# A change to a kernel

A Trainium2 kernel in Tile for eight cores. Each change is traced through the code before it is run; then its result is given, and at the end why.

## The inputs

From the reference program:

~~~python
kernel_name = 'mk_flamingo_gated_d1_seqx_r4_21e41c'
~~~

The reference program's inputs, by name, type and shape, before any split over the cores:

~~~text
x: bfloat16 [8, 256, 512]
ctx_2048: bfloat16 [8, 256, 512]
g_xattn: bfloat16 [1]
g_ffn: bfloat16 [1]
L0_ffn_norm_w: bfloat16 [512]
L0_ffn_gate_w: bfloat16 [16, 512]
L0_ffn_gate_b: bfloat16 [16]
L0_ffn_w1: bfloat16 [16, 1024, 512]
L0_ffn_b1: bfloat16 [16, 1024]
L0_ffn_w2: bfloat16 [16, 512, 512]
L0_ffn_b2: bfloat16 [16, 512]
~~~

## The kernel

This version passes the check below. Lines that stand in the diff are not repeated here, as marked.

~~~python
from concourse import bass, mybir
import concourse.tile as tile
BF = mybir.dt.bfloat16
F32 = mybir.dt.float32
I32 = mybir.dt.int32
U32 = mybir.dt.uint32
ALU = mybir.AluOpType
ACT = mybir.ActivationFunctionType
AX = mybir.AxisListType
GROUP = [list(range(8))]
SILU_CAP = 11.914 / (1.0 + 2.718281828459045 ** -11.914)
def input_shard_spec():
    e8 = ("core_a", "core_b", "hbm")
    return {
        "x": (e8, None, None),
        "ctx_2048": (e8, None, None),
        "L0_ffn_w1": (e8, None, None),
        "L0_ffn_b1": (e8, None),
        "L0_ffn_w2": (e8, None, None),
    }
def kernel(tc, ins, outs):
    nc = tc.nc
# ... lines 23 to 30 stand in the diff
        tc.sbuf_pool(name="wstage", bufs=1) as wsp,
        tc.sbuf_pool(name="moe", bufs=2) as mp,
        tc.psum_pool(name="psmm", bufs=5) as pmm,
        tc.psum_pool(name="pstr", bufs=2) as ptr,
        tc.psum_pool(name="pssm", bufs=1) as psm,
    ):
        x_sb = cp.tile([128, 2, 512], BF, name="x_sb")
        c_sb = cp.tile([128, 2, 512], BF, name="c_sb")
        nc.sync.dma_start(out=x_sb[:], in_=x[0].rearrange("(p b) f -> p b f", b=2))
        nc.scalar.dma_start(out=c_sb[:], in_=ctx[0].rearrange("(p b) f -> p b f", b=2))
# ... lines 41 to 52 stand in the diff
        nc.sync.dma_start(out=b2s[:], in_=b2[:, :])
# ... lines 54 to 98 stand in the diff
        vt = cp.tile([128, 4, 256], BF, name="vt")
        pvt = ptr.tile([128, 1024], BF, name="ptr")
# ... lines 101 to 143 stand in the diff
            nc.tensor.transpose(psmall[:, 16 + k * 16 : 32 + k * 16], gw[:, k * 128 : k * 128 + 128], ident[0:16, 0:16])
# ... lines 145 to 211 stand in the diff
            for k in range(4):
                pw = ptr.tile([128, 1024], BF, name="ptr")
# ... lines 214 to 348 stand in the diff
~~~

## The check

Each version is built for the chip and then run in the instruction-level simulator with its race detector on. The run must end, and the outputs must be finite and agree with the reference within bounds. A version can fail by a data race, a semaphore race, a deadlock, NaN or inf, wrong values, a read of memory that it has not written, or a refusal by the build. The simulator fills memory that was never written with NaN and refuses most reads of bytes that still belong to an earlier tile. Tile gives a tile its slot at its first write; tiles of one tag take their slots in the order in which the code first writes them, while other ready work may be reordered; a deadlock over slots is found when the kernel is built. The race detector takes semaphore waits and drains, with what follows from them, as order. Queue order serves between TensorE's matmuls and transposes, except in the row-tile case below; on another engine it does not order a compute instruction's write after an earlier compute instruction's read, whatever the distance. It also counts as data races, when nothing orders them, two engines on one PSUM bank and 32-partition quadrant, reads included; two matmuls from different row tiles of one tiling mode into one bank and quadrant; and two Pool instructions in which different Q7 cores both read or both write the same 16 partitions, the cores being counted from each operand's start partition. A wait on an engine's compute instruction covers its earlier compute instructions. Most reads of SBUF or PSUM bytes last written under another tensor's name are refused, padding included.

## Change 1, to the kernel above

~~~diff
--- before.py
+++ after.py
@@ -23,8 +23,11 @@
     x, ctx = ins["x"], ins["ctx_2048"]
     w1, w2, b1, b2 = ins["L0_ffn_w1"], ins["L0_ffn_w2"], ins["L0_ffn_b1"], ins["L0_ffn_b2"]
     out = outs[0]
-    t_all = nc.dram_tensor("t_all", [2048, 512], BF)
-    dacc = nc.dram_tensor("dacc", [2176, 512], BF)
+    NT = 1024
+    DUMP = 128
+    t_all = [nc.dram_tensor(f"t_all{b}", [NT, 512], BF) for b in range(2)]
+    dacc = [nc.dram_tensor(f"dacc{b}", [NT + DUMP, 512], BF) for b in range(2)]
+    PE = mybir.EngineType.PE
     with (
         tc.sbuf_pool(name="const", bufs=1) as cp,
         tc.sbuf_pool(name="work", bufs=2) as wp,
@@ -41,12 +44,12 @@
         gx = cp.tile([128, 2], BF, name="gx")
         nc.sync.dma_start(out=gx[:, 0:1], in_=ins["g_xattn"][:].unsqueeze(0).to_broadcast([128, 1]))
         nc.sync.dma_start(out=gx[:, 1:2], in_=ins["g_ffn"][:].unsqueeze(0).to_broadcast([128, 1]))
+        nw4 = cp.tile([4, 128], BF, name="nw4")
+        nc.sync.dma_start(out=nw4[:], in_=ins["L0_ffn_norm_w"][:].rearrange("(k p) -> k p", p=128))
         gw = cp.tile([16, 512], BF, name="gw")
         nc.sync.dma_start(out=gw[:], in_=ins["L0_ffn_gate_w"][:, :])
         gb = cp.tile([1, 16], BF, name="gb")
         nc.sync.dma_start(out=gb[:], in_=ins["L0_ffn_gate_b"][:].unsqueeze(0))
-        nw4 = cp.tile([4, 128], BF, name="nw4")
-        nc.sync.dma_start(out=nw4[:], in_=ins["L0_ffn_norm_w"][:].rearrange("(k p) -> k p", p=128))
         b1r = cp.tile([8, 256], BF, name="b1r")
         nc.sync.dma_start(out=b1r[:], in_=b1[:, :].rearrange("e (c q) -> (e c) q", q=256))
         b2s = cp.tile([16, 512], BF, name="b2s")
@@ -54,45 +57,45 @@
         w1s = wsp.tile([128, 2, 4, 1024], BF, name="w1s")
         w2s = wsp.tile([128, 2, 4, 512], BF, name="w2s")
         for e in range(2):
-            nc.scalar.dma_start(out=w1s[:, e], in_=w1[e].rearrange("(c p t) h -> p c (t h)", p=128, t=2))
-        for e in range(2):
+            nc.sync.dma_start(out=w1s[:, e], in_=w1[e].rearrange("(c p t) h -> p c (t h)", p=128, t=2))
             nc.sync.dma_start(out=w2s[:, e], in_=w2[e].rearrange("(q p) i -> p q i", p=128))
-        zero = cp.tile([128, 8704], BF, name="zero")
-        nc.vector.memset(zero[:], 0.0)
-        nc.sync.dma_start(out=dacc[:, :].rearrange("(p a) f -> p (a f)", p=128), in_=zero[:])
+        onesb = cp.tile([128, 128], BF, name="onesb")
+        nc.vector.memset(onesb[:], 1.0)
+        mhalf = cp.tile([128, 4], F32, name="mhalf")
+        nc.vector.memset(mhalf[:], -0.5)
         ident = cp.tile([128, 128], BF, name="ident")
-        onesb = cp.tile([128, 128], BF, name="onesb")
         tri = cp.tile([128, 128], BF, name="tri")
-        nc.vector.memset(onesb[:], 1.0)
         nc.gpsimd.affine_select(out=ident[:], in_=onesb[:], pattern=[[-1, 128]], compare_op=ALU.is_equal, fill=0.0, base=0, channel_multiplier=1)
         nc.gpsimd.affine_select(out=tri[:], in_=onesb[:], pattern=[[1, 128]], compare_op=ALU.is_gt, fill=0.0, base=0, channel_multiplier=-1)
         iota = cp.tile([128, 128], BF, name="iota")
         nc.gpsimd.iota(iota[:], pattern=[[1, 128]], base=0, channel_multiplier=0, allow_small_or_imprecise_dtypes=True)
-        cval = cp.tile([128, 2, 2, 8, 2], F32, name="cval")
-        nc.gpsimd.iota(cval[:, 0], pattern=[[0, 2], [256, 8], [0, 2]], base=-4096, channel_multiplier=0, allow_small_or_imprecise_dtypes=True)
-        nc.gpsimd.iota(cval[:, 1], pattern=[[0, 2], [0, 8], [1, 2]], base=0, channel_multiplier=2, allow_small_or_imprecise_dtypes=True)
+        hio = cp.tile([128, 8], F32, name="hio")
+        nc.gpsimd.iota(hio[:], pattern=[[128, 8]], base=-4096, channel_multiplier=0, allow_small_or_imprecise_dtypes=True)
+        vals = cp.tile([128, 2, 2, 8, 3], BF, name="vals")
+        for b in range(2):
+            nc.gpsimd.iota(vals[:, b, :, :, 0], pattern=[[0, 2], [128, 8]], base=-2048, channel_multiplier=0, allow_small_or_imprecise_dtypes=True)
+            nc.gpsimd.iota(vals[:, b, :, :, 1], pattern=[[0, 2], [0, 8]], base=0, channel_multiplier=1, allow_small_or_imprecise_dtypes=True)
         dump = cp.tile([128, 1], F32, name="dump")
-        nc.gpsimd.iota(dump[:], pattern=[[0, 1]], base=2048, channel_multiplier=1, allow_small_or_imprecise_dtypes=True)
-        mhalf = cp.tile([128, 2], F32, name="mhalf")
-        nc.vector.memset(mhalf[:], -0.5)
-        epsc = cp.tile([128, 1], F32, name="epsc")
-        nc.vector.memset(epsc[:], 1e-5)
+        nc.gpsimd.iota(dump[:], pattern=[[0, 1]], base=NT, channel_multiplier=1, allow_small_or_imprecise_dtypes=True)
+        thr = cp.tile([1, 4, 4], F32, name="thr")
+        nc.gpsimd.iota(thr[:], pattern=[[0, 4], [128, 4]], base=0, channel_multiplier=0, allow_small_or_imprecise_dtypes=True)
+        zero = cp.tile([128, 512], BF, name="zero")
+        nc.gpsimd.memset(zero[:], 0.0)
+        for b in range(2):
+            nc.sync.dma_start(out=dacc[b][:, :].rearrange("(p a) f -> p a f", p=128), in_=zero[:].unsqueeze(1).to_broadcast([128, (NT + DUMP) // 128, 512]))
         th = cp.tile([128, 2], F32, name="th")
         nc.scalar.activation(out=th[:], in_=gx[:], func=ACT.Tanh)
         thh = cp.tile([128, 1], F32, name="thh")
-        nc.vector.tensor_scalar(out=thh[:], in0=th[:, 0:1], scalar1=0.5, scalar2=None, op0=ALU.mult)
-        def mean_rstd(src, tag):
-            st = wp.tile([128, 2, 6], F32, name="st" + tag)
-            mv = wp.tile([128, 2, 2], F32, name="mv" + tag)
-            for b in range(2):
-                nc.vector.bn_stats(out=st[:, b], in_=src[:, b])
-                nc.vector.bn_aggr(out=mv[:, b], in_=st[:, b])
-            ve = wp.tile([128, 2], F32, name="ve" + tag)
-            nc.vector.tensor_scalar(out=ve[:], in0=mv[:, :, 1], scalar1=1e-5, scalar2=None, op0=ALU.add)
-            rs = wp.tile([128, 2], F32, name="rs" + tag)
-            nc.gpsimd.tensor_tensor(out=rs[:], in0=ve[:], in1=mhalf[:], op=ALU.pow)
-            return mv, rs
-        mvx, rsx = mean_rstd(x_sb, "x")
+        nc.scalar.activation(out=thh[:], in_=th[:, 0:1], func=ACT.Copy, scale=0.5)
+        st = wp.tile([128, 2, 6], F32, name="stx")
+        mvx = wp.tile([128, 2, 2], F32, name="mvx")
+        for b in range(2):
+            nc.vector.bn_stats(out=st[:, b], in_=x_sb[:, b])
+            nc.vector.bn_aggr(out=mvx[:, b], in_=st[:, b])
+        rsx = wp.tile([128, 2], F32, name="rsx")
+        vex = wp.tile([128, 2], F32, name="vex")
+        nc.vector.tensor_scalar(out=vex[:], in0=mvx[:, :, 1], scalar1=1e-5, scalar2=None, op0=ALU.add)
+        nc.gpsimd.tensor_tensor(out=rsx[:], in0=vex[:], in1=mhalf[:, 0:2], op=ALU.pow)
         q_sb = cp.tile([128, 2, 512], BF, name="q_sb")
         for b in range(2):
             nc.vector.tensor_scalar(out=q_sb[:, b], in0=x_sb[:, b], scalar1=mvx[:, b, 0:1], scalar2=rsx[:, b : b + 1], op0=ALU.subtract, op1=ALU.mult)
@@ -101,43 +104,39 @@
         for i in range(4):
             for b in range(2):
                 nc.tensor.transpose(pvt[:, i * 256 + b * 128 : i * 256 + b * 128 + 128], c_sb[:, b, i * 128 : i * 128 + 128], ident[:])
-        nc.vector.tensor_copy(out=vt[:].rearrange("p a b -> p (a b)"), in_=pvt[:])
+        nc.scalar.activation(out=vt[:].rearrange("p a b -> p (a b)"), in_=pvt[:], func=ACT.Copy)
         sv = cp.tile([128, 2], F32, name="sv")
         junk = cp.tile([128, 512], BF, name="junk")
         xs = cp.tile([128, 2, 512], F32, name="xs")
         svt = cp.tile([128, 2], F32, name="svt")
         for b in range(2):
             nc.scalar.activation(out=junk[:], in_=c_sb[:, b], func=ACT.Copy, accum_out=sv[:, b : b + 1])
-            nc.vector.tensor_tensor(out=svt[:, b : b + 1], in0=sv[:, b : b + 1], in1=thh[:], op=ALU.mult)
-            nc.vector.tensor_scalar(out=xs[:, b], in0=x_sb[:, b], scalar1=svt[:, b : b + 1], scalar2=None, op0=ALU.add)
         s_sb = cp.tile([128, 4, 512], BF, name="s_sb")
         for i in range(4):
             ps = pmm.tile([128, 512], F32, name="mm")
             for b in range(2):
                 nc.tensor.matmul(ps[:], lhsT=q_sb[:, b, i * 128 : i * 128 + 128], rhs=c_sb[:, b], start=b == 0, stop=b == 1)
             nc.scalar.activation(out=s_sb[:, i], in_=ps[:], func=ACT.Tanh, scale=1.0 / 32.0)
+        nc.vector.tensor_tensor(out=svt[:], in0=sv[:], in1=thh[:].to_broadcast([128, 2]), op=ALU.mult)
+        for b in range(2):
+            nc.vector.tensor_scalar(out=xs[:, b], in0=x_sb[:, b], scalar1=svt[:, b : b + 1], scalar2=None, op0=ALU.add)
         x1 = cp.tile([128, 2, 512], F32, name="x1")
+        st1 = wp.tile([128, 2, 6], F32, name="st1")
+        mv1 = wp.tile([128, 2, 2], F32, name="mv1")
+        vv = wp.tile([128, 2, 2], F32, name="vv")
+        rr = wp.tile([128, 2, 2], F32, name="rr")
+        t_sb = cp.tile([128, 2, 512], BF, name="t_sb")
         for b in range(2):
             po = pmm.tile([128, 512], F32, name="mm")
             for i in range(4):
                 nc.tensor.matmul(po[:], lhsT=vt[:, i, b * 128 : b * 128 + 128], rhs=s_sb[:, i], start=i == 0, stop=i == 3)
             nc.vector.scalar_tensor_tensor(out=x1[:, b], in0=po[:], scalar=thh[:, 0:1], in1=xs[:, b], op0=ALU.mult, op1=ALU.add)
-        mv1, rs1 = mean_rstd(x1, "1")
-        ms = wp.tile([128, 2], F32, name="ms")
-        nc.vector.tensor_tensor(out=ms[:], in0=rs1[:], in1=rs1[:], op=ALU.mult)
-        nc.vector.tensor_tensor(out=ms[:], in0=ms[:], in1=mv1[:, :, 1], op=ALU.mult)
-        nc.vector.tensor_scalar(out=ms[:], in0=ms[:], scalar1=1e-5, scalar2=None, op0=ALU.add)
-        rr = wp.tile([128, 2], F32, name="rr")
-        nc.gpsimd.tensor_tensor(out=rr[:], in0=ms[:], in1=mhalf[:], op=ALU.pow)
-        nc.vector.tensor_tensor(out=rr[:], in0=rr[:], in1=rs1[:], op=ALU.mult)
-        t_sb = cp.tile([128, 2, 512], BF, name="t_sb")
-        for b in range(2):
-            nc.vector.tensor_scalar(out=t_sb[:, b], in0=x1[:, b], scalar1=mv1[:, b, 0:1], scalar2=rr[:, b : b + 1], op0=ALU.subtract, op1=ALU.mult)
-        t_rows = t_all[:, :].rearrange("(r p b) f -> r p (b f)", r=8, p=128)
-        with tc.collective(replica_groups=GROUP, shared_outs=[t_all[:, :]], sems=1) as cc:
-            (rv,) = cc.sems
-            inc = cc.remote_dma_broadcast_einops(t_all[:, :].rearrange("(q b) f -> q (b f)", b=2), t_sb[:].rearrange("p b f -> p (b f)"), remote_sem=rv, repeat="R p f -> S (R p) f")
-            cc.wait_inc(rv, inc, acquire=[t_all[:, :]])
+            nc.vector.bn_stats(out=st1[:, b], in_=x1[:, b])
+            nc.vector.bn_aggr(out=mv1[:, b], in_=st1[:, b])
+            nc.vector.tensor_scalar(out=vv[:, b, 0:1], in0=mv1[:, b, 1:2], scalar1=1.0 + 1e-5, scalar2=1e-10, op0=ALU.mult, op1=ALU.add)
+            nc.vector.tensor_scalar(out=vv[:, b, 1:2], in0=mv1[:, b, 1:2], scalar1=1e-5, scalar2=None, op0=ALU.add)
+            nc.gpsimd.tensor_tensor(out=rr[:, b], in0=vv[:, b], in1=mhalf[:, 0:2], op=ALU.pow)
+            nc.vector.tensor_scalar(out=t_sb[:, b], in0=x1[:, b], scalar1=mv1[:, b, 0:1], scalar2=rr[:, b, 0:1], op0=ALU.subtract, op1=ALU.mult)
         psmall = ptr.tile([128, 1024], BF, name="ptr")
         nc.tensor.transpose(psmall[:, 0:4], nw4[:], ident[0:4, 0:4])
         for k in range(4):
@@ -145,67 +144,118 @@
         for tt in range(2):
             nc.tensor.transpose(psmall[:, 96 + tt * 8 : 104 + tt * 8], b1r[:].rearrange("q (p t) -> q t p", t=2)[:, tt], ident[0:8, 0:8])
         nw = cp.tile([128, 4], F32, name="nw")
-        nc.vector.tensor_copy(out=nw[:], in_=psmall[:, 0:4])
+        nc.scalar.activation(out=nw[:], in_=psmall[:, 0:4], func=ACT.Copy)
         gwt = cp.tile([128, 4, 16], BF, name="gwt")
         for k in range(4):
-            nc.vector.tensor_scalar(out=gwt[:, k], in0=psmall[:, 16 + k * 16 : 32 + k * 16], scalar1=nw[:, k : k + 1], scalar2=None, op0=ALU.mult)
+            nc.scalar.activation(out=gwt[:, k], in_=psmall[:, 16 + k * 16 : 32 + k * 16], func=ACT.Copy, scale=nw[:, k : k + 1])
         b1a = cp.tile([128, 8], F32, name="b1a")
         b1b = cp.tile([128, 8], F32, name="b1b")
-        nc.vector.tensor_scalar(out=b1a[:], in0=psmall[:, 96:104], scalar1=1.702, scalar2=None, op0=ALU.mult)
-        nc.vector.tensor_scalar(out=b1b[:], in0=psmall[:, 104:112], scalar1=1.0, scalar2=None, op0=ALU.add)
-        tt_sb = cp.tile([128, 4, 256], BF, name="tt_sb")
-        ptt = ptr.tile([128, 1024], BF, name="ptr")
-        for k in range(4):
-            for b in range(2):
-                nc.tensor.transpose(ptt[:, k * 256 + b * 128 : k * 256 + b * 128 + 128], t_sb[:, b, k * 128 : k * 128 + 128], ident[:])
-        nc.vector.tensor_copy(out=tt_sb[:].rearrange("p a b -> p (a b)"), in_=ptt[:])
-        plg = psm.tile([128, 2, 16], F32, name="sm")
-        for b in range(2):
-            for k in range(4):
-                nc.tensor.matmul(plg[:, b], lhsT=tt_sb[:, k, b * 128 : b * 128 + 128], rhs=gwt[:, k], start=k == 0, stop=False)
-            nc.tensor.matmul(plg[:, b], lhsT=onesb[0:1, :], rhs=gb[:], start=False, stop=True)
-        lg = cp.tile([128, 2, 24], F32, name="lg")
-        NEG = -3.0e38
-        nc.vector.memset(lg[:], NEG)
-        nc.vector.tensor_copy(out=lg[:, :, 0:16], in_=plg[:])
-        g16 = cp.tile([128, 2, 16], BF, name="g16")
-        gsum = wp.tile([128, 2], F32, name="gsum")
-        grec = wp.tile([128, 2], F32, name="grec")
-        for b in range(2):
-            v8 = wp.tile([128, 8], F32, name="v8")
-            nc.vector.max(out=v8[:], in_=lg[:, b, 0:16])
-            nv = wp.tile([128, 1], F32, name="nv")
-            nc.vector.tensor_scalar(out=nv[:], in0=v8[:, 0:1], scalar1=-1.0, scalar2=None, op0=ALU.mult)
-            nc.vector.memset(v8[:, 4:8], NEG)
-            rp = wp.tile([128, 24], F32, name="rp")
-            nc.vector.match_replace(out=rp[:], in_to_replace=v8[:], in_values=lg[:, b], imm_value=NEG)
-            mk = wp.tile([128, 16], F32, name="mk")
-            nc.vector.tensor_tensor(out=mk[:], in0=lg[:, b, 0:16], in1=rp[:, 0:16], op=ALU.not_equal)
-            ex = wp.tile([128, 16], F32, name="ex")
-            nc.scalar.activation(out=ex[:], in_=lg[:, b, 0:16], func=ACT.Exp, bias=nv[:, 0:1])
-            exm = wp.tile([128, 16], F32, name="exm")
-            nc.vector.scalar_tensor_tensor(out=exm[:], in0=ex[:], scalar=1.0, in1=mk[:], op0=ALU.mult, op1=ALU.mult, accum_out=gsum[:, b : b + 1])
-            nc.vector.reciprocal(out=grec[:, b : b + 1], in_=gsum[:, b : b + 1])
-            nc.vector.tensor_scalar(out=g16[:, b], in0=exm[:], scalar1=grec[:, b : b + 1], scalar2=None, op0=ALU.mult)
-        pgt = ptr.tile([16, 2, 128], BF, name="ptr")
-        for b in range(2):
-            nc.tensor.transpose(pgt[:, b], g16[:, b], ident[:])
+        nc.scalar.activation(out=b1a[:], in_=psmall[:, 96:104], func=ACT.Copy, scale=1.702)
+        nc.scalar.activation(out=b1b[:], in_=psmall[:, 104:112], func=ACT.Copy, bias=1.0)
+        gall = cp.tile([16, 256], BF, name="gall")
         gt = cp.tile([16, 256], BF, name="gt")
-        nc.vector.tensor_copy(out=gt[:], in_=pgt[:].rearrange("p b t -> p (b t)"))
-        gall = cp.tile([16, 256], BF, name="gall")
-        with tc.collective(replica_groups=GROUP, shared_outs=[gall[:]], sems=1) as cc:
-            (rv,) = cc.sems
-            inc = cc.remote_dma_broadcast_einops(gall[:], gt[:], remote_sem=rv, rearrange="R (S e) t -> S (R e) t")
-            cc.wait_inc(rv, inc, acquire=[gall[:]])
-        base = cp.tile([128, 2, 512], F32, name="base")
-        nmr = wp.tile([128, 2], F32, name="nmr")
-        for b in range(2):
-            pb = pmm.tile([128, 512], F32, name="mm")
-            nc.tensor.matmul(pb[:], lhsT=gt[:, b * 128 : b * 128 + 128], rhs=b2s[:], start=True, stop=True)
-            yb = wp.tile([128, 512], F32, name="yb")
-            nc.vector.tensor_scalar(out=yb[:], in0=x1[:, b], scalar1=mv1[:, b, 0:1], scalar2=rs1[:, b : b + 1], op0=ALU.subtract, op1=ALU.mult)
-            nc.vector.tensor_tensor(out=yb[:], in0=yb[:], in1=pb[:], op=ALU.add)
-            nc.vector.scalar_tensor_tensor(out=base[:, b], in0=yb[:], scalar=th[:, 1:2], in1=x1[:, b], op0=ALU.mult, op1=ALU.add)
+        with tc.collective(replica_groups=GROUP, shared_outs=[t_all[0][:, :], t_all[1][:, :], gall[:]], sems=3) as cc:
+            incs = []
+            for b in range(2):
+                incs.append(cc.remote_dma_broadcast_einops(t_all[b][:, :], t_sb[:, b], remote_sem=cc.sems[b], repeat="R p f -> S (R p) f"))
+            tt_sb = cp.tile([128, 2, 4, 128], BF, name="tt_sb")
+            plg = psm.tile([128, 2, 16], F32, name="sm")
+            lg = cp.tile([128, 2, 24], F32, name="lg")
+            NEG = -3.0e38
+            nc.vector.memset(lg[:], NEG)
+            for b in range(2):
+                ptt = ptr.tile([128, 512], BF, name="ptr")
+                for k in range(4):
+                    nc.tensor.transpose(ptt[:, k * 128 : k * 128 + 128], t_sb[:, b, k * 128 : k * 128 + 128], ident[:])
+                nc.vector.tensor_copy(out=tt_sb[:, b].rearrange("p a b -> p (a b)"), in_=ptt[:])
+                for k in range(4):
+                    nc.tensor.matmul(plg[:, b], lhsT=tt_sb[:, b, k], rhs=gwt[:, k], start=k == 0, stop=False)
+                nc.tensor.matmul(plg[:, b], lhsT=onesb[0:1, :], rhs=gb[:], start=False, stop=True)
+            nc.vector.tensor_copy(out=lg[:, :, 0:16], in_=plg[:])
+            g16 = cp.tile([128, 2, 16], BF, name="g16")
+            gsum = wp.tile([128, 2], F32, name="gsum")
+            grec = wp.tile([128, 2], F32, name="grec")
+            v8 = wp.tile([128, 2, 8], F32, name="v8")
+            nv = wp.tile([128, 2], F32, name="nv")
+            rp = wp.tile([128, 2, 24], F32, name="rp")
+            mk = wp.tile([128, 2, 16], F32, name="mk")
+            ex = wp.tile([128, 2, 16], F32, name="ex")
+            exm = wp.tile([128, 2, 16], F32, name="exm")
+            for b in range(2):
+                nc.vector.max(out=v8[:, b], in_=lg[:, b, 0:16])
+            nc.vector.tensor_scalar(out=nv[:], in0=v8[:, :, 0], scalar1=-1.0, scalar2=None, op0=ALU.mult)
+            nc.vector.memset(v8[:, :, 4:8], NEG)
+            for b in range(2):
+                nc.scalar.activation(out=ex[:, b], in_=lg[:, b, 0:16], func=ACT.Exp, bias=nv[:, b : b + 1])
+                nc.vector.match_replace(out=rp[:, b], in_to_replace=v8[:, b], in_values=lg[:, b], imm_value=NEG)
+            nc.vector.tensor_tensor(out=mk[:], in0=lg[:, :, 0:16], in1=rp[:, :, 0:16], op=ALU.not_equal)
+            for b in range(2):
+                nc.vector.scalar_tensor_tensor(out=exm[:, b], in0=ex[:, b], scalar=1.0, in1=mk[:, b], op0=ALU.mult, op1=ALU.mult, accum_out=gsum[:, b : b + 1])
+            nc.vector.reciprocal(out=grec[:], in_=gsum[:])
+            nc.vector.tensor_tensor(out=g16[:], in0=exm[:], in1=grec[:].unsqueeze(2).to_broadcast([128, 2, 16]), op=ALU.mult)
+            pgt = ptr.tile([16, 2, 128], BF, name="ptr")
+            for b in range(2):
+                nc.tensor.transpose(pgt[:, b], g16[:, b], ident[:])
+            nc.vector.tensor_copy(out=gt[:], in_=pgt[:].rearrange("p b t -> p (b t)"))
+            inc = cc.remote_dma_broadcast_einops(gall[:], gt[:], remote_sem=cc.sems[2], rearrange="R (S e) t -> S (R e) t")
+            cc.wait_inc(cc.sems[2], inc, acquire=[gall[:]])
+            for b in range(2):
+                cc.wait_inc(cc.sems[b], incs[b], acquire=[t_all[b][:, :]])
+        pg = ptr.tile([128, 2, 8, 2], BF, name="ptr")
+        for b in range(2):
+            nc.tensor.transpose(pg[:, b].rearrange("p r e -> p (r e)"), gall[:, b * 128 : b * 128 + 128], ident[0:16, 0:16])
+        m = cp.tile([128, 8, 2, 2], BF, name="m")
+        nc.vector.tensor_scalar(out=m[:].rearrange("p r b e -> p b r e"), in0=pg[:], scalar1=0.0, scalar2=None, op0=ALU.is_gt)
+        pp = psm.tile([128, 9, 2, 2], F32, name="sm")
+        mr = m[:].rearrange("p r b e -> p r (b e)")
+        ppr = pp[:].rearrange("p r b e -> p r (b e)")
+        nc.tensor.matmul(pp[:, 0:8].rearrange("p r b e -> p (r b e)"), lhsT=tri[:], rhs=m[:].rearrange("p r b e -> p (r b e)"), start=True, stop=False, skip_group_check=True)
+        for r in range(8):
+            nc.tensor.matmul(ppr[:, 8], lhsT=onesb[:], rhs=mr[:, r], start=r == 0, stop=r == 7, skip_group_check=True)
+        for r in range(7):
+            nc.tensor.matmul(ppr[:, r + 1 : 8], lhsT=onesb[:], rhs=mr[:, r].unsqueeze(1).to_broadcast([128, 7 - r, 4]), start=False, stop=r == 6, skip_group_check=True)
+        posi = cp.tile([128, 2, 2, 8], I32, name="posi")
+        nc.vector.tensor_copy(out=posi[:].rearrange("p b e r -> p r b e"), in_=pp[:, 0:8])
+        lo = cp.tile([128, 2, 2, 8], I32, name="lo")
+        nc.vector.tensor_scalar(out=lo[:], in0=posi[:], scalar1=127, scalar2=None, op0=ALU.bitwise_and)
+        hi = cp.tile([128, 2, 2, 8], F32, name="hi")
+        nc.vector.scalar_tensor_tensor(out=hi[:].rearrange("p b e r -> p r b e"), in0=m[:], scalar=-4096.0, in1=pp[:, 0:8], op0=ALU.mult, op1=ALU.add)
+        nc.vector.tensor_tensor(out=hi[:], in0=hi[:], in1=lo[:], op=ALU.subtract)
+        nc.vector.tensor_copy(out=vals[:, :, :, :, 2].rearrange("p b e r -> p b r e"), in_=pg[:])
+        cf = cp.tile([1, 4], F32, name="cf")
+        nc.vector.tensor_copy(out=cf[:], in_=ppr[0:1, 8])
+        extf = cp.tile([1, 4, 4], F32, name="extf")
+        nc.vector.tensor_tensor(out=extf[:], in0=cf[:].unsqueeze(2).to_broadcast([1, 4, 4]), in1=thr[:], op=ALU.is_gt)
+        nc.vector.tensor_scalar(out=extf[:], in0=extf[:], scalar1=511.0, scalar2=1.0, op0=ALU.mult, op1=ALU.add)
+        nc.vector.tensor_scalar(out=extf[:, :, 0], in0=cf[:], scalar1=1.0, scalar2=512.0, op0=ALU.max, op1=ALU.min)
+        exti = cp.tile([1, 16], I32, name="exti")
+        nc.vector.tensor_copy(out=exti[:], in_=extf[:].rearrange("p a b -> p (a b)"))
+        cmx = cp.tile([1, 2], I32, name="cmx")
+        nc.vector.tensor_tensor(out=cmx[:], in0=cf[:].rearrange("p (b e) -> p b e", e=2)[:, :, 0], in1=cf[:].rearrange("p (b e) -> p b e", e=2)[:, :, 1], op=ALU.max)
+        amat = cp.tile([128, 2, 2, 8, 128], BF, name="amat")
+        hsel = cp.tile([128, 2, 16, 8], BF, name="hsel")
+        rmat = cp.tile([128, 2, 2, 8, 3, 8], BF, name="rmat")
+        gate = cp.tile([128, 2, 2, 8], F32, name="gate")
+        idf = cp.tile([128, 2, 2, 8], F32, name="idf")
+        sidx = cp.tile([128, 2, 2, 8], U32, name="sidx")
+        gidx = cp.tile([128, 2, 2, 8], U32, name="gidx")
+        def index(b):
+            hf = hi[:, b].rearrange("p e r -> p (e r)")
+            nc.vector.tensor_tensor(out=hsel[:, b], in0=hio[:].unsqueeze(1).to_broadcast([128, 16, 8]), in1=hf.unsqueeze(2).to_broadcast([128, 16, 8]), op=ALU.is_equal)
+            nc.vector.tensor_tensor(
+                out=rmat[:, b].rearrange("p e r c h -> p (e r) c h"), in0=hsel[:, b].unsqueeze(2).to_broadcast([128, 16, 3, 8]),
+                in1=vals[:, b].rearrange("p e r c -> p (e r) c").unsqueeze(3).to_broadcast([128, 16, 3, 8]), op=ALU.mult)
+            for e in range(2):
+                nc.vector.tensor_tensor(out=amat[:, b, e], in0=iota[:].unsqueeze(1).to_broadcast([128, 8, 128]), in1=lo[:, b, e].unsqueeze(2).to_broadcast([128, 8, 128]), op=ALU.is_equal)
+                pl = psm.tile([128, 3, 8], F32, name="sm")
+                for r in range(8):
+                    nc.tensor.matmul(pl[:].rearrange("p c h -> p (c h)"), lhsT=amat[:, b, e, r], rhs=rmat[:, b, e, r].rearrange("p c h -> p (c h)"), start=r == 0, stop=r == 7)
+                nc.vector.tensor_scalar(out=idf[:, b, e], in0=pl[:, 0], scalar1=2048.0, scalar2=None, op0=ALU.add)
+                nc.vector.tensor_tensor(out=idf[:, b, e], in0=idf[:, b, e], in1=pl[:, 1], op=ALU.add)
+                nc.vector.tensor_scalar(out=gidx[:, b, e], in0=idf[:, b, e], scalar1=NT - 1.0, scalar2=None, op0=ALU.min)
+                nc.vector.tensor_scalar(out=sidx[:, b, e], in0=idf[:, b, e], scalar1=dump[:, 0:1], scalar2=None, op0=ALU.min)
+                nc.vector.tensor_copy(out=gate[:, b, e], in_=pl[:, 2])
+        index(0)
         w1t = cp.tile([128, 2, 4, 2, 512], BF, name="w1t")
         w2t = cp.tile([128, 2, 4, 512], BF, name="w2t")
         for e in range(2):
@@ -214,135 +264,124 @@
                 for tt in range(2):
                     for c in range(4):
                         nc.tensor.transpose(pw[:, tt * 512 + c * 128 : tt * 512 + c * 128 + 128], w1s[:, e, c, tt * 512 + k * 128 : tt * 512 + k * 128 + 128], ident[:])
-                dst = w1t[:, e, k].rearrange("p t i -> p (t i)")
-                if k % 2 == 0:
-                    nc.scalar.activation(out=dst, in_=pw[:], func=ACT.Copy, scale=nw[:, k : k + 1])
-                else:
-                    nc.vector.tensor_scalar(out=dst, in0=pw[:], scalar1=nw[:, k : k + 1], scalar2=None, op0=ALU.mult)
+                nc.scalar.activation(out=w1t[:, e, k].rearrange("p t i -> p (t i)"), in_=pw[:], func=ACT.Copy, scale=nw[:, k : k + 1])
             for k2 in range(2):
                 pw = ptr.tile([128, 1024], BF, name="ptr")
                 for kk in range(2):
                     for q in range(4):
                         k = k2 * 2 + kk
                         nc.tensor.transpose(pw[:, kk * 512 + q * 128 : kk * 512 + q * 128 + 128], w2s[:, e, q, k * 128 : k * 128 + 128], ident[:])
-                dst = w2t[:, e, k2 * 2 : k2 * 2 + 2].rearrange("p k d -> p (k d)")
-                if k2 == 0:
-                    nc.scalar.activation(out=dst, in_=pw[:], func=ACT.Copy, scale=1.0 / 1.702)
-                else:
-                    nc.vector.tensor_scalar(out=dst, in0=pw[:], scalar1=1.0 / 1.702, scalar2=None, op0=ALU.mult)
-        pg = ptr.tile([128, 2, 8, 2], BF, name="ptr")
-        for b in range(2):
-            nc.tensor.transpose(pg[:, b].rearrange("p r e -> p (r e)"), gall[:, b * 128 : b * 128 + 128], ident[0:16, 0:16])
-        gm = cp.tile([128, 2, 8, 2], F32, name="gm")
-        nc.vector.tensor_copy(out=gm[:].rearrange("p e r b -> p b r e"), in_=pg[:])
-        gmf = gm[:].rearrange("p e r b -> p (e r b)")
-        m = cp.tile([128, 32], F32, name="m")
-        nc.vector.tensor_scalar(out=m[:], in0=gmf, scalar1=0.0, scalar2=None, op0=ALU.is_gt)
-        mb = cp.tile([128, 32], BF, name="mb")
-        nc.vector.tensor_copy(out=mb[:], in_=m[:])
-        pp = psm.tile([128, 2, 32], F32, name="sm")
-        nc.tensor.matmul(pp[:, 0], lhsT=tri[:], rhs=mb[:], start=True, stop=True)
-        nc.tensor.matmul(pp[:, 1], lhsT=onesb[:], rhs=mb[:], start=True, stop=True)
-        tot = cp.tile([128, 32], F32, name="tot")
-        nc.vector.tensor_copy(out=tot[:], in_=pp[:, 1])
-        zz = cp.tile([128, 16], F32, name="zz")
-        nc.vector.memset(zz[:], 0.0)
-        cum = cp.tile([128, 32], F32, name="cum")
-        for e in range(2):
-            nc.vector.tensor_tensor_scan(out=cum[:, e * 16 : e * 16 + 16], data0=tot[:, e * 16 : e * 16 + 16], data1=zz[:], initial=0.0, op0=ALU.add, op1=ALU.add)
-        pos = cp.tile([128, 32], F32, name="pos")
-        nc.vector.tensor_tensor(out=pos[:], in0=cum[:], in1=tot[:], op=ALU.subtract)
-        nc.vector.tensor_tensor(out=pos[:], in0=pos[:], in1=pp[:, 0], op=ALU.add)
-        posi = cp.tile([128, 32], I32, name="posi")
-        nc.vector.tensor_copy(out=posi[:], in_=pos[:])
-        hii = cp.tile([128, 32], I32, name="hii")
-        nc.vector.tensor_scalar(out=hii[:], in0=posi[:], scalar1=7, scalar2=None, op0=ALU.arith_shift_right)
-        loi = cp.tile([128, 32], I32, name="loi")
-        nc.vector.tensor_scalar(out=loi[:], in0=posi[:], scalar1=127, scalar2=None, op0=ALU.bitwise_and)
-        hif = cp.tile([128, 32], F32, name="hif")
-        nc.vector.tensor_copy(out=hif[:], in_=hii[:])
-        lof = cp.tile([128, 32], F32, name="lof")
-        nc.vector.tensor_copy(out=lof[:], in_=loi[:])
-        cnt = cp.tile([1, 2], I32, name="cnt")
-        nc.vector.tensor_copy(out=cnt[:], in_=cum[0:1].rearrange("p (e j) -> p e j", e=2)[:, :, 15])
-        amat = cp.tile([128, 32, 128], BF, name="amat")
-        for j in range(32):
-            nc.vector.tensor_scalar(out=amat[:, j], in0=iota[:], scalar1=lof[:, j : j + 1], scalar2=None, op0=ALU.is_equal)
-        cv = cp.tile([128, 3, 32], F32, name="cv")
-        cvf = cval[:].rearrange("p c e r b -> p c (e r b)")
-        for c in range(2):
-            nc.vector.tensor_tensor(out=cv[:, c], in0=cvf[:, c], in1=m[:], op=ALU.mult)
-        nc.vector.tensor_copy(out=cv[:, 2], in_=gmf)
-        rmat = cp.tile([128, 32, 3, 16], BF, name="rmat")
-        hsel = cp.tile([128, 32, 16], F32, name="hsel")
-        nc.vector.tensor_tensor(out=hsel[:], in0=iota[:, 0:16].unsqueeze(1).to_broadcast([128, 32, 16]), in1=hif[:].unsqueeze(2).to_broadcast([128, 32, 16]), op=ALU.is_equal)
-        for c in range(3):
-            nc.vector.tensor_tensor(out=rmat[:, :, c], in0=hsel[:], in1=cv[:, c].unsqueeze(2).to_broadcast([128, 32, 16]), op=ALU.mult)
-        pl = psm.tile([128, 2, 3, 16], F32, name="sm")
-        for e in range(2):
-            for j in range(16):
-                jj = e * 16 + j
-                nc.tensor.matmul(pl[:, e].rearrange("p c h -> p (c h)"), lhsT=amat[:, jj], rhs=rmat[:, jj].rearrange("p c h -> p (c h)"), start=j == 0, stop=j == 15)
-        lst = cp.tile([128, 2, 3, 16], F32, name="lst")
-        nc.vector.tensor_copy(out=lst[:], in_=pl[:])
-        idf = cp.tile([128, 2, 16], F32, name="idf")
-        nc.vector.scalar_tensor_tensor(out=idf[:], in0=lst[:, :, 0], scalar=4096.0, in1=lst[:, :, 1], op0=ALU.add, op1=ALU.add)
-        sidx = cp.tile([128, 2, 16], U32, name="sidx")
-        nc.vector.tensor_scalar(out=sidx[:], in0=idf[:], scalar1=dump[:, 0:1], scalar2=None, op0=ALU.min)
-        gidx = cp.tile([128, 2, 16], U32, name="gidx")
-        nc.vector.tensor_scalar(out=gidx[:], in0=idf[:], scalar1=2047.0, scalar2=None, op0=ALU.min)
-        def chunk(e, c):
-            xt = mp.tile([128, 4, 512], BF, name="xt")
+                nc.scalar.activation(out=w2t[:, e, k2 * 2 : k2 * 2 + 2].rearrange("p k d -> p (k d)"), in_=pw[:], func=ACT.Copy, scale=1.0 / 1.702)
+        regs = nc.values_load_multi_w_load_instructions(exti[0:1, :], engines=(PE,), min_val=1, max_val=512, skip_runtime_bounds_check_because="clamped to [1, 512] on DVE")[1]
+        moves = [nc.tensor.move_shape([nc.tensor.shape_register(i)], [[(1, regs[i])]]) for i in range(16)]
+        sreg = [nc.tensor.shape_register(i) for i in range(16)]
+        def after(inst, idx):
+            tc.add_manual_dep(inst.ins, moves[idx].ins.name, mybir.DependencyInfo(mybir.DependencyClass.NoSync, mybir.DependencyReason.DATA), reason="shape register")
+        def gather(b, e, c):
+            xgs = []
             for ti in range(4):
-                h = c * 4 + ti
-                xg = mp.tile([128, 512], BF, name="xg", bufs=4)
-                nc.gpsimd.indirect_dma_start(out=xg[:], out_offset=None, in_=t_all[:, :], in_offset=bass.IndirectOffsetOnAxis(ap=gidx[:, e, h : h + 1], axis=0))
+                xg = mp.tile([128, 512], BF, name="xg" if c == 0 else "xgo", bufs=8 if c == 0 else 4)
+                nc.gpsimd.indirect_dma_start(out=xg[:], out_offset=None, in_=t_all[b][:, :], in_offset=bass.IndirectOffsetOnAxis(ap=gidx[:, b, e, c * 4 + ti : c * 4 + ti + 1], axis=0))
+                xgs.append(xg)
+            return xgs
+        def flip(xgs, name="xt"):
+            xt = mp.tile([128, 4, 512], BF, name=name, bufs=1 if name == "xto" else 2)
+            for ti in range(4):
                 pt = ptr.tile([128, 4, 128], BF, name="ptr")
                 for k in range(4):
-                    nc.tensor.transpose(pt[:, k], xg[:, k * 128 : k * 128 + 128], ident[:])
+                    nc.tensor.transpose(pt[:, k], xgs[ti][:, k * 128 : k * 128 + 128], ident[:])
                 nc.scalar.activation(out=xt[:, :, ti * 128 : ti * 128 + 128], in_=pt[:], func=ACT.Copy)
-            act = mp.tile([128, 4, 512], BF, name="act")
+            return xt
+        def mlp(b, e, c, xt):
+            dyn = c == 0
+            seg = (b * 2 + e) * 4
+            act = mp.tile([128, 4, 512], BF, name="act" if dyn else "acto", bufs=2 if dyn else 1)
             for io in range(4):
-                pa = pmm.tile([128, 512], F32, name="mm")
-                for k in range(4):
-                    nc.tensor.matmul(pa[:], lhsT=w1t[:, e, k, 0, io * 128 : io * 128 + 128], rhs=xt[:, k], start=k == 0, stop=k == 3)
-                pb = pmm.tile([128, 512], F32, name="mm")
-                for k in range(4):
-                    nc.tensor.matmul(pb[:], lhsT=w1t[:, e, k, 1, io * 128 : io * 128 + 128], rhs=xt[:, k], start=k == 0, stop=k == 3)
-                g = mp.tile([128, 512], BF, name="g")
-                nc.scalar.activation(out=g[:], in_=pa[:], func=ACT.Silu, scale=1.702, bias=b1a[:, e * 4 + io : e * 4 + io + 1])
-                gc = mp.tile([128, 512], BF, name="gc")
+                pab = []
+                for tt in range(2):
+                    pa = pmm.tile([128, 512], F32, name="mm")
+                    for k in range(4):
+                        lhs = w1t[:, e, k, tt, io * 128 : io * 128 + 128]
+                        if dyn:
+                            mm = nc.tensor.matmul(pa[:].shape_from_register(sreg[seg]), lhsT=lhs, rhs=xt[:, k].shape_from_register(sreg[seg]), start=k == 0, stop=k == 3)
+                            after(mm, seg)
+                        else:
+                            nc.tensor.matmul(pa[:], lhsT=lhs, rhs=xt[:, k], start=k == 0, stop=k == 3)
+                    pab.append(pa)
+                g = mp.tile([128, 512], BF, name="g" if dyn else "go")
+                nc.scalar.activation(out=g[:], in_=pab[0][:], func=ACT.Silu, scale=1.702, bias=b1a[:, e * 4 + io : e * 4 + io + 1])
+                gc = mp.tile([128, 512], BF, name="gc" if dyn else "gco")
                 nc.vector.tensor_scalar(out=gc[:], in0=g[:], scalar1=SILU_CAP, scalar2=None, op0=ALU.min)
-                bb = mp.tile([128, 512], BF, name="bb")
-                nc.vector.tensor_scalar(out=bb[:], in0=pb[:], scalar1=b1b[:, e * 4 + io : e * 4 + io + 1], scalar2=8.0, op0=ALU.add, op1=ALU.min)
+                bb = mp.tile([128, 512], BF, name="bb" if dyn else "bbo")
+                nc.vector.tensor_scalar(out=bb[:], in0=pab[1][:], scalar1=b1b[:, e * 4 + io : e * 4 + io + 1], scalar2=8.0, op0=ALU.add, op1=ALU.min)
                 nc.vector.scalar_tensor_tensor(out=act[:, io], in0=bb[:], scalar=-6.0, in1=gc[:], op0=ALU.max, op1=ALU.mult)
             for ti in range(4):
                 h = c * 4 + ti
                 py = pmm.tile([128, 512], F32, name="mm")
                 for k in range(4):
-                    nc.tensor.matmul(py[:], lhsT=act[:, k, ti * 128 : ti * 128 + 128], rhs=w2t[:, e, k], start=k == 0, stop=k == 3)
-                yt = mp.tile([128, 512], BF, name="yt", bufs=4)
-                nc.scalar.activation(out=yt[:], in_=py[:], func=ACT.Copy, scale=lst[:, e, 2, h : h + 1])
-                nc.gpsimd.indirect_dma_start(
-                    out=dacc[:, :], out_offset=bass.IndirectOffsetOnAxis(ap=sidx[:, e, h : h + 1], axis=0), in_=yt[:], in_offset=None,
+                    lhs = act[:, k, ti * 128 : ti * 128 + 128]
+                    if dyn and ti > 0:
+                        mm = nc.tensor.matmul(py[:].shape_from_register(sreg[seg + ti]), lhsT=lhs, rhs=w2t[:, e, k].shape_from_register(sreg[seg + ti]), start=k == 0, stop=k == 3)
+                        after(mm, seg + ti)
+                    else:
+                        nc.tensor.matmul(py[:], lhsT=lhs, rhs=w2t[:, e, k], start=k == 0, stop=k == 3)
+                yt = mp.tile([128, 512], BF, name="yt" if dyn else "yto", bufs=4 if dyn else 2)
+                nc.scalar.activation(out=yt[:], in_=py[:], func=ACT.Copy, scale=gate[:, b, e, h : h + 1])
+                sc = nc.gpsimd.indirect_dma_start(
+                    out=dacc[b][:, :], out_offset=bass.IndirectOffsetOnAxis(ap=sidx[:, b, e, h : h + 1], axis=0), in_=yt[:], in_offset=None,
                     compute_op=ALU.add if e == 1 else ALU.bypass,
                 )
-        for e in range(2):
-            chunk(e, 0)
-            n_e = nc.values_load(cnt[0:1, e : e + 1], min_val=0, max_val=2048) if hasattr(nc, "values_load") else None
-            for c in range(1, 4):
-                with tc.If(n_e > 512 * c):
-                    chunk(e, c)
-        delta = cp.tile([128, 1024], BF, name="delta")
-        with tc.collective(replica_groups=GROUP, shared_outs=[delta[:]], shared_ins=[dacc[0:2048, :]], sems=1) as cc:
-            (rv,) = cc.sems
-            inc = cc.remote_dma_broadcast_einops(delta[:], dacc[0:2048, :].rearrange("(q b) f -> q (b f)", b=2), remote_sem=rv, reduce="R (S p) f -> S p f", op=ALU.add)
-            cc.wait_inc(rv, inc, acquire=[delta[:]], acquire_for_writing=[dacc[0:2048, :]])
-        fin = cp.tile([128, 1024], BF, name="fin")
-        nc.vector.scalar_tensor_tensor(out=fin[:], in0=delta[:], scalar=th[:, 1:2], in1=base[:].rearrange("p b f -> p (b f)"), op0=ALU.mult, op1=ALU.add)
-        oall = cp.tile([128, 8, 1024], BF, name="oall")
-        with tc.collective(replica_groups=GROUP, shared_outs=[oall[:]], sems=1) as cc:
-            (rv,) = cc.sems
-            inc = cc.remote_dma_broadcast_einops(oall[:], fin[:], remote_sem=rv, repeat="R p f -> S p R f")
-            cc.wait_inc(rv, inc, acquire=[oall[:]])
-        nc.sync.dma_start(out=out[:, :, :].rearrange("r (p b) f -> p r (b f)", b=2), in_=oall[:])
+                key = f"sc{b}{e}{c}"
+                tc.add_to_no_dep_group(key, sc.ins)
+                if ti > 0:
+                    tc.declare_no_dep(sc.ins, group=key, reason="tiles of one expert scatter to distinct rows")
+        def overflow(b):
+            with tc.If(ovf[b] > 512):
+                for e in range(2):
+                    mlp(b, e, 1, flip(gather(b, e, 1), "xto"))
+        delta = [cp.tile([128, 8, 512], BF, name=f"delta{b}") for b in range(2)]
+        oall = [cp.tile([128, 8, 512], BF, name=f"oall{b}") for b in range(2)]
+        base = cp.tile([128, 2, 512], F32, name="base")
+        fin = cp.tile([128, 2, 512], BF, name="fin")
+        def exchange(b):
+            with tc.collective(replica_groups=GROUP, shared_outs=[delta[b][:]], shared_ins=[dacc[b][0:NT, :]], sems=1) as cc:
+                (rv,) = cc.sems
+                inc = cc.remote_dma_broadcast_einops(delta[b][:], dacc[b][0:NT, :], remote_sem=rv, rearrange="R (S p) f -> S p R f")
+                cc.wait_inc(rv, inc, acquire=[delta[b][:]], acquire_for_writing=[dacc[b][0:NT, :]])
+        def finish(b):
+            pd = pmm.tile([128, 512], F32, name="mm")
+            for r in range(8):
+                nc.tensor.matmul(pd[:], lhsT=ident[:], rhs=delta[b][:, r], start=r == 0, stop=r == 7)
+            nc.vector.scalar_tensor_tensor(out=fin[:, b], in0=pd[:], scalar=th[:, 1:2], in1=base[:, b], op0=ALU.mult, op1=ALU.add)
+            with tc.collective(replica_groups=GROUP, shared_outs=[oall[b][:]], sems=1) as cc:
+                (rv,) = cc.sems
+                inc = cc.remote_dma_broadcast_einops(oall[b][:], fin[:, b], remote_sem=rv, repeat="R p f -> S p R f")
+                cc.wait_inc(rv, inc, acquire=[oall[b][:]])
+            nc.sync.dma_start(out=out[:, :, :].rearrange("r (p b) f -> p b r f", b=2)[:, b], in_=oall[b][:])
+        ga0 = gather(0, 0, 0)
+        xa0 = flip(ga0)
+        ga1 = gather(0, 1, 0)
+        index(1)
+        mlp(0, 0, 0, xa0)
+        xa1 = flip(ga1)
+        gb0 = gather(1, 0, 0)
+        mlp(0, 1, 0, xa1)
+        xb0 = flip(gb0)
+        gb1 = gather(1, 1, 0)
+        for b in range(2):
+            pb = pmm.tile([128, 512], F32, name="mm")
+            nc.tensor.matmul(pb[:], lhsT=gt[:, b * 128 : b * 128 + 128], rhs=b2s[:], start=True, stop=True)
+            yb = wp.tile([128, 512], F32, name="yb")
+            nc.vector.tensor_scalar(out=yb[:], in0=x1[:, b], scalar1=mv1[:, b, 0:1], scalar2=rr[:, b, 1:2], op0=ALU.subtract, op1=ALU.mult)
+            nc.vector.tensor_tensor(out=yb[:], in0=yb[:], in1=pb[:], op=ALU.add)
+            nc.vector.scalar_tensor_tensor(out=base[:, b], in0=yb[:], scalar=th[:, 1:2], in1=x1[:, b], op0=ALU.mult, op1=ALU.add)
+        ovf = [nc.values_load(cmx[0:1, b : b + 1], min_val=0, max_val=NT) for b in range(2)]
+        overflow(0)
+        exchange(0)
+        mlp(1, 0, 0, xb0)
+        finish(0)
+        xb1 = flip(gb1)
+        mlp(1, 1, 0, xb1)
+        overflow(1)
+        exchange(1)
+        finish(1)
~~~

### Trace

1. Hunks in order.
- DRAM: `t_all` and `dacc` become two tensors each, 1024 and 1024+128 rows.
- Loads: `nw4` moves earlier; w1s moves to the sync queue.
- Constants: `hio`, `vals`, `thr` are added; `zero` shrinks to 512 columns.
- Attention: some copies move to ScalarE; statistics are taken per half.
- One collective with three semaphores sends t in halves and `gall`.
- Routing: `pp` becomes [128,9,2,2] in tag "sm"; `index(b)` builds lists per half.
- Experts: column counts come from registers through `shape_from_register`; `gather`, `flip`, `mlp`, `overflow`, `exchange`, `finish` are added, and `dacc` is exchanged per half.

2. DRAM shapes. `repeat="R p f -> S (R p) f"` puts 8·128 = 1024 rows of 512 in `t_all[b]`. Global id is r·128+p, and `vals` holds -2048+128r and p, so 2048 + sum gives 128r+p for a single token. `dacc[b]` has 1152 = 128·9 rows, zeroed through nine broadcast blocks. Dump rows 1024+p end at 1151. These agree.

3. Does `nw` have a writer? `nw4` is loaded by DMA, transposed into `psmall[:, 0:4]`, and copied by ScalarE before its use as `scale`. The writer stands. All of `psmall` that is read (0:4, 16:80, 96:112) is written by transposes.

4. Norm algebra: `vv0 = v(1+1e-5)+1e-10`, power -0.5. The old form is rs1/sqrt(v·rs1²+1e-5), with rs1² = 1/(v+1e-5), so 1/sqrt(v+1e-5(v+1e-5)). Equal. `rr[:, b, 1]` is the old rs1. The value is kept.

5. PSUM space: 5 + 2 + 1 = 8 banks, unchanged. In SBUF the large tiles (w1s 16, w1t 16, w2s 8, w2t 8, amat 8, delta 16, oall 16 KiB, the moe tags about 54, the rest about 40) sum to roughly 185 KiB against about 208. No tight total.

6. Slots of xg: 8 buffers, four per gather. ga0 and ga1 fill eight; gb0 is first written after `flip(ga0)` in code order; gb1 comes after `flip(ga1)`. xt has two buffers: xa0, xa1; xb0 needs xa0's readers, all in `mlp(0, 0, 0, xa0)` earlier; xb1 needs xa1's readers, already issued. No slot cycle appears. Tag "sm" with one buffer runs plg, pp, then pl four times, each read out before the next first write; pp's readers (posi, hi, cf) all precede pl.

7. The groups in pp. Columns 0..31 are written by `lhsT=tri[:] ... start=True, stop=False`. Then `ppr[:, 8]`, columns 32..35, is written with `start=r == 0`. Both are in one bank and the same quadrants. The Trainium skill's PSUM page says a starting matmul clears the written bits of the whole 2 KiB bank over its quadrants, not the data. So after that start, the bits of columns 0..31 are clear. Next, `for r in range(7)` writes `ppr[:, r + 1 : 8]` with `start=False`. At r=0 columns 4..31 find the bit clear and overwrite: the tri product is lost there. At r=1 columns 8..31 add; at r=6 columns 28..31 add. Columns 0..3 keep tri. Column group 8 accumulates its eight terms without interruption, so the counts are right. `skip_group_check=True` silences the group check but not the bits.

8. Effect: for rank 0 positions are correct. For rank 1 every selected token has position = total of rank 0, say 32, whatever its partition. With top 4 of 16 experts, about 32 of a rank's 128 tokens choose one expert, so about 32 tokens fall on one slot. In `index`, row 32 sums about 32 entries of (-2048+128): about -61000, plus p sums near 2000, plus 2048: near -57000. `gidx` takes `min(-57000, 1023)` into U32; there is no lower clamp. The Trainium skill does not say how a negative fp32 becomes uint32: a wrap gives a row far outside t_all, a saturation gives row 0. Either way the lists are wrong and most tokens are absent from them. Final values would be wrong at the least.

9. The register shapes. `extf` entry 0 of each (b,e) is count clamped to [1,512], about 256 for 1024 tokens. Entries 1..3 are 512 where count > 128·ti, else 1. Layout: cf index is b·2+e, and seg = (b·2+e)·4, matching. `after` ties each dynamic matmul behind its move. For count 256, entry 2 (256 > 256) is 1, entry 3 is 1.

10. What is read after them? `nc.tensor.matmul(pa[:].shape_from_register(sreg[seg]), ...)` writes about 256 columns of pa. No other instruction writes pa. Then `nc.scalar.activation(out=g[:], in_=pab[0][:], ...)` reads all 512 columns, and `in0=pab[1][:]` likewise. Does something cover columns 256..511? Tag "mm" has five slots: the four ps tiles took slots 0..3, po slots 4 and 0, each writing a full 512 columns. The first pa of `mlp(0,0,0)` takes slot 1, whose columns 256..511 were last written by an earlier tile (ps). No memset precedes it. By the check, most reads of bytes still belonging to an earlier tile are refused. The same holds for py: with entry 3 = 1, one column is written and `in_=py[:]` reads 512.

11. Could the counts be 512 everywhere? Eight experts' worth of pairs per half: 1024·4/16 = 256 on average; all four lists would need at least 512. Drawn data will not do so on every core. The read therefore happens on every schedule.

12. Scatter ordering: tiles of one expert are declared free of deps because rows are distinct; with the broken lists rows could repeat if saturated to 0, which would let accumulates meet. That comes after the pa read. The e=1 tile 0 keeps its dependency on e=0. `exchange` uses dacc after overflow. The delta sum through `ident` uses 8 matmuls, start at r=0, which is sound.

13. Weighing. Step 7 makes the routing lists wrong with certainty; its first visible effect may be an index out of range in the first gather, or only wrong values at the end. Step 10 is met inside the first expert call, before any output is compared, and is a read of another tile's bytes. Both early routes land in the same class; wrong values is the runner-up should such stale PSUM reads be tolerated and the casts saturate. The forecast is a refused stale or out-of-range access.

Verdict before the run: it reads memory that it has not written, or goes out of bounds (chance of passing: 3 in 100).

### Result

The version read memory that it had not written, or went out of bounds.

~~~text
concourse.bass_interp.WorkerFailure: Worker process crashed during simulation: 1 (exit code 1), 2 (exit code 1), 3 (exit code 1), 4 (exit code 1), 5 (exit code 1), 6 (exit code 1), 7 (exit code 1), 8 (exit code 1)
Worker 1 raised RuntimeError: Attempt to read data for psum tensor mm_708 (id: 35) accessed memory that's potentially conflicting with
- mm_202 (line 116, id: 3)
(The other workers' errors are in this exception's `raised`, and on stderr.)
~~~

## Trying a fix

Step 10 found it: mm_708 is an "mm" tile read at full width after a register-shaped matmul wrote less, and line 116 created mm_202, one of the ps tiles. A zero fill gives each such tile its own bytes and keeps the shapes. Step 7's lost tri product is mended too.

~~~diff
--- before.py
+++ after.py
@@ -25,5 +25,5 @@
     out = outs[0]
     NT = 1024
-    DUMP = 128
+    DUMP = 1024
     t_all = [nc.dram_tensor(f"t_all{b}", [NT, 512], BF) for b in range(2)]
     dacc = [nc.dram_tensor(f"dacc{b}", [NT + DUMP, 512], BF) for b in range(2)]
@@ -76,6 +76,6 @@
             nc.gpsimd.iota(vals[:, b, :, :, 0], pattern=[[0, 2], [128, 8]], base=-2048, channel_multiplier=0, allow_small_or_imprecise_dtypes=True)
             nc.gpsimd.iota(vals[:, b, :, :, 1], pattern=[[0, 2], [0, 8]], base=0, channel_multiplier=1, allow_small_or_imprecise_dtypes=True)
-        dump = cp.tile([128, 1], F32, name="dump")
-        nc.gpsimd.iota(dump[:], pattern=[[0, 1]], base=NT, channel_multiplier=1, allow_small_or_imprecise_dtypes=True)
+        dump = cp.tile([128, 8], F32, name="dump")
+        nc.gpsimd.iota(dump[:], pattern=[[128, 8]], base=NT, channel_multiplier=1, allow_small_or_imprecise_dtypes=True)
         thr = cp.tile([1, 4, 4], F32, name="thr")
         nc.gpsimd.iota(thr[:], pattern=[[0, 4], [128, 4]], base=0, channel_multiplier=0, allow_small_or_imprecise_dtypes=True)
@@ -210,9 +210,8 @@
         mr = m[:].rearrange("p r b e -> p r (b e)")
         ppr = pp[:].rearrange("p r b e -> p r (b e)")
+        nc.vector.memset(ppr[:, 8], 0.0)
         nc.tensor.matmul(pp[:, 0:8].rearrange("p r b e -> p (r b e)"), lhsT=tri[:], rhs=m[:].rearrange("p r b e -> p (r b e)"), start=True, stop=False, skip_group_check=True)
         for r in range(8):
-            nc.tensor.matmul(ppr[:, 8], lhsT=onesb[:], rhs=mr[:, r], start=r == 0, stop=r == 7, skip_group_check=True)
-        for r in range(7):
-            nc.tensor.matmul(ppr[:, r + 1 : 8], lhsT=onesb[:], rhs=mr[:, r].unsqueeze(1).to_broadcast([128, 7 - r, 4]), start=False, stop=r == 6, skip_group_check=True)
+            nc.tensor.matmul(ppr[:, r + 1 : 9], lhsT=onesb[:], rhs=mr[:, r].unsqueeze(1).to_broadcast([128, 8 - r, 4]), start=False, stop=r == 7, skip_group_check=True)
         posi = cp.tile([128, 2, 2, 8], I32, name="posi")
         nc.vector.tensor_copy(out=posi[:].rearrange("p b e r -> p r b e"), in_=pp[:, 0:8])
@@ -254,5 +253,5 @@
                 nc.vector.tensor_tensor(out=idf[:, b, e], in0=idf[:, b, e], in1=pl[:, 1], op=ALU.add)
                 nc.vector.tensor_scalar(out=gidx[:, b, e], in0=idf[:, b, e], scalar1=NT - 1.0, scalar2=None, op0=ALU.min)
-                nc.vector.tensor_scalar(out=sidx[:, b, e], in0=idf[:, b, e], scalar1=dump[:, 0:1], scalar2=None, op0=ALU.min)
+                nc.vector.tensor_tensor(out=sidx[:, b, e], in0=idf[:, b, e], in1=dump[:], op=ALU.min)
                 nc.vector.tensor_copy(out=gate[:, b, e], in_=pl[:, 2])
         index(0)
@@ -301,4 +300,6 @@
                 for tt in range(2):
                     pa = pmm.tile([128, 512], F32, name="mm")
+                    if dyn:
+                        nc.vector.memset(pa[:], 0.0)
                     for k in range(4):
                         lhs = w1t[:, e, k, tt, io * 128 : io * 128 + 128]
@@ -319,4 +320,6 @@
                 h = c * 4 + ti
                 py = pmm.tile([128, 512], F32, name="mm")
+                if dyn and ti > 0:
+                    nc.vector.memset(py[:], 0.0)
                 for k in range(4):
                     lhs = act[:, k, ti * 128 : ti * 128 + 128]
~~~

Every column read from pa and py is now written under its own name, and columns beyond the count stay finite and meet a zero gate. The counts of pp form one chain after one start. Separate dump blocks per tile keep the unordered scatters of one expert on distinct rows. Remaining risks are dependencies around declare_no_dep, register shapes inside the scheduler, and a race on the half-wise exchange; no slot cycle is added. Chance of passing: 62 in 100.

The patched version passed the check.

The run confirms that pa and py are no longer read stale, and no second fault showed; the patched version was not run on a chip. The patch cures: all 512 columns are written under each tile's own name. It adds 44 Vector fills (eight pa and three py in each of four `mlp` calls), each ahead of its matmuls. The fill of `ppr[:, 8]` is spare by the bit rule. The `pp` and dump hunks were not tested alone.

## Why change 1 failed

The rule is the check's: most reads of bytes that still belong to an earlier tile are refused. Before the change every matmul into an "mm" tile wrote all 512 columns that its consumers read.

On a chip the stale columns would likely not have harmed the result (not run). The columns of pa past the count are padding tokens, and a py tile cut to one column holds padding rows only. Each feeds only its own output row, with gate 0, and `sidx` sends that row to the dump rows.

Two further faults stood behind it, and no run showed either. The totals fault in `pp` gives wrong numbers by the zero-region rule of the PSUM page in the Trainium skill: a starting matmul clears the bits of its whole bank in the quadrants that it writes. And scatters declared independent must not share rows, dump rows included, since two DMAs' writes are not ordered. The exchange sends only `dacc[b][0:NT, :]`, so the shared dump rows could not have changed the outputs.

The trace in hindsight. The forecast was right, and step 10 decided it. Its recount holds: four ps and two po tiles fill slots 0 to 4 and 0 again, so the first pa follows a ps tile, if slots rotate.

Step 12 is false where it says that rows "could repeat if saturated to 0", only "with the broken lists". Correct lists repeat rows too: with count 256, tiles 2 and 3 are all padding, and both scatter to 1024+p while declared free of dependencies. The patched version gives each tile of a chunk its own dump rows.

Step 7's bit-clearing argument stands but was not tested alone; the patched version lacks that fault. Step 11's "Eight experts' worth" is misnamed: the 1024 tokens of a half come from eight ranks, and the average of 256 per expert is right. Step 8 left the negative cast open. Step 13's early stop in the first gather did not come. The "rest about 40" in step 5 was an estimate.

To carry over. When a matmul's column count becomes a register value, compare the columns written with those its consumers read, and ask whose bytes fill the remainder of a rotating PSUM slot. When scatters are declared independent, check the padding rows as well.
